# A change to a kernel

A Trainium2 kernel in Tile for eight cores. Each change is traced through the code before it is run; then its result is given, and at the end why.

## The inputs

From the reference program:

~~~python
kernel_name = 'mk_adaln_d1_jaxref_r8_700f6c'
~~~

The reference program's inputs, by name, type and shape, before any split over the cores:

~~~text
L0_attn_hidden_states: bfloat16 [4, 1024, 128]
L0_attn_Wqkv: bfloat16 [384, 128]
L0_attn_bqkv: bfloat16 [384]
L0_attn_Wd: bfloat16 [128, 128]
L0_attn_bd: bfloat16 [128]
L0_ffn_Wq: bfloat16 [512, 128]
L0_ffn_keys: bfloat16 [4, 128, 2, 64]
L0_ffn_down_embed: bfloat16 [2048, 128]
L0_ffn_up_embed: bfloat16 [2048, 128]
L0_ffn_Wg: bfloat16 [512, 128]
L0_ffn_Wu: bfloat16 [512, 128]
L0_ffn_Wd: bfloat16 [128, 512]
L0_c: bfloat16 [4, 128]
L0_wmod: bfloat16 [128, 768]
~~~

## The kernel

This version passes the check below.

~~~python
import math
import numpy as np
import ml_dtypes
import concourse.bass as bass
import concourse.tile as tile
from concourse import mybir
from concourse.kernels.custom_comms.mesh import tile_mesh_allgather_device, tile_mesh_alltoall_device
BF = mybir.dt.bfloat16
F32 = mybir.dt.float32
U32 = mybir.dt.uint32
Alu = mybir.AluOpType
Act = mybir.ActivationFunctionType
AX = mybir.AxisListType
GRP = [list(range(8))]
NF = 15
def input_shard_spec():
    return {}
def _consts():
    cols = {}
    parts = []
    pos = 0
    def put(name, arr):
        nonlocal pos
        a = np.zeros((128, arr.shape[1]), np.float32)
        a[: arr.shape[0]] = arr
        cols[name] = (pos, arr.shape[1])
        parts.append(a)
        pos += arr.shape[1]
    put("ident", np.eye(128))
    loc = np.arange(128) % 32
    put("maskL", (np.arange(32)[None] < loc[:, None]).astype(np.float32))
    put("bones", np.repeat(np.eye(4), 32, 0))
    put("eye32", (np.arange(32)[None] == loc[:, None]).astype(np.float32))
    put("iota", np.tile(np.arange(128, dtype=np.float32)[None], (128, 1)))
    put("oneB", np.stack([(np.arange(128) // 32 == b) for b in range(4)]).astype(np.float32))
    c14 = np.zeros((128, 4))
    c14[14::32, 2:4] = 1.0
    put("c14", c14)
    t = np.arange(1024, dtype=np.float32)
    C, S = np.cos(t), np.sin(t)
    Tq = np.zeros((128, 1024))
    Tk = np.zeros((128, 1024))
    sc = 8.0 ** -0.5
    for hh in range(4):
        o = 32 * hh
        Tq[o : o + 2] = C
        Tq[o + 2 : o + 8] = 1
        Tq[o + 8 : o + 10] = C
        Tq[o + 10] = -S
        Tq[o + 11] = S
        Tq[o + 12] = -S
        Tq[o + 13] = S
        Tk[o : o + 2] = C
        Tk[o + 2 : o + 8] = 1
        Tk[o + 8] = -S
        Tk[o + 9] = S
        Tk[o + 10 : o + 12] = C
        Tk[o + 12] = -S
        Tk[o + 13] = S
        Tk[o + 14] = 1
    put("Tq", Tq * sc)
    put("Tk", Tk)
    cb = np.concatenate(parts, 1)
    qf = list(range(8)) + [0, 1, 1, 0, 1, 0]
    kf = list(range(8)) + [1, 0, 0, 1, 1, 0]
    arr = np.zeros((2, 128, 576), np.float32)
    for half in range(2):
        for g in range(2):
            for hh in range(4):
                head = half * 8 + hh * 2 + g
                for f in range(14):
                    arr[half, head * 8 + qf[f], g * 128 + hh * 32 + f] = 1
                    arr[half, head * 8 + kf[f], 256 + g * 128 + hh * 32 + f] = 1
        for c in range(64):
            arr[half, half * 64 + c, 512 + c] = 1
    bf = ml_dtypes.bfloat16
    return cb.astype(bf), cols, arr.reshape(256, 576).astype(bf)
def kernel(tc, ins, outs):
    nc = tc.nc
    out = outs[0]
    x = ins["L0_attn_hidden_states"]
    cb_np, CC, arr_np = _consts()
    NCB = cb_np.shape[1]
    cbd = nc.inline_tensor(cb_np, name="cbtab")
    arrd = nc.inline_tensor(arr_np, name="arrtab")
    pid = nc.partition_id()
    bidx = pid // 2
    half = pid % 2
    def mm(o, l, r, start=True, stop=True, **k):
        return nc.tensor.matmul(o, l, r, start=start, stop=stop, skip_group_check=True, **k)
    sp_cm = tc.sbuf_pool(name="main", bufs=1)
    sp = sp_cm.__enter__()
    cb = sp.tile([128, NCB], BF, name="cb")
    arr = sp.tile([128, 576], BF, name="arr")
    wqkv = sp.tile([128, 3, 128], BF, name="wqkv")
    bqkv = sp.tile([128, 3], BF, name="bqkv")
    wmod = sp.tile([128, 768], BF, name="wmod")
    call = sp.tile([4, 128], BF, name="call")
    cown = sp.tile([128, 1], BF, name="cown")
    xres = sp.tile([128, 4, 128], BF, name="xres")
    wd_n = sp.tile([128, 128], BF, name="wd_n")
    bd = sp.tile([1, 128], BF, name="bd")
    rla = tc.sbuf_pool(name="rolla", bufs=2)
    ra = rla.__enter__()
    rl = tc.sbuf_pool(name="roll", bufs=2)
    rp = rl.__enter__()
    x_sb = rp.tile([128, 8, 128], BF, name="x_sb", tag="SW")
    xn = rp.tile([128, 8, 128], BF, name="xn", tag="SW")
    down_n = rp.tile([128, 16, 128], BF, name="down_n", tag="Q", bufs=1)
    stg = rp.tile([128, 32, 128], BF, name="stg", tag="Y", bufs=1)
    wq_n, keys_n, wg_n, wu_n, wdf_n = (stg[:, 4 * k : 4 * k + 4, :] for k in range(5))
    up_n = sp.tile([128, 16, 128], BF, name="up_n")
    def C(name, rows=128, a=0, n=None):
        p, w = CC[name]
        return cb[0:rows, p + a : p + a + (w if n is None else n)]
    c0 = CC["Tq"][0]
    nc.sync.dma_start(out=x_sb[:], in_=x[bass.ds(bidx, 1), :, :].rearrange("o (n p) d -> p (o n) d", p=128))
    nc.scalar.dma_start(out=cb[:, 0:c0], in_=cbd[:, 0:c0])
    nc.sync.dma_start(out=arr[:], in_=arrd[bass.ds(half * 128, 128), :])
    nc.scalar.dma_start(out=wqkv[:], in_=ins["L0_attn_Wqkv"].rearrange("(s p) d -> p s d", p=128))
    nc.sync.dma_start(out=cown[:], in_=ins["L0_c"][bass.ds(bidx, 1), :].rearrange("o p -> p o"))
    nc.scalar.dma_start(out=wmod[:], in_=ins["L0_wmod"][:, :])
    nc.sync.dma_start(out=bqkv[:], in_=ins["L0_attn_bqkv"].rearrange("(s p) -> p s", p=128))
    nc.scalar.dma_start(out=cb[:, c0:NCB], in_=cbd[:, c0:NCB])
    nc.sync.dma_start(out=call[:], in_=ins["L0_c"][:, :])
    nc.sync.dma_start(out=wd_n[:], in_=ins["L0_attn_Wd"][:, :])
    nc.sync.dma_start(out=bd[:], in_=ins["L0_attn_bd"].rearrange("(o d) -> o d", o=1))
    for t in range(4):
        nc.gpsimd.dma_start(out=xres[:, t, :], in_=x[:, bass.ds(pid * 32 + 256 * t, 32), :])
    wq = ins["L0_ffn_Wq"].rearrange("(p h n) d -> p n h d", p=2, h=4)
    nc.sync.dma_start(out=wq_n[0:64], in_=wq[0])
    nc.sync.dma_start(out=wq_n[64:128], in_=wq[1])
    nc.sync.dma_start(out=keys_n, in_=ins["L0_ffn_keys"].rearrange("h k p n -> k h (p n)"))
    nc.sync.dma_start(out=down_n[:], in_=ins["L0_ffn_down_embed"].rearrange("(a p) d -> p a d", p=128))
    nc.sync.dma_start(out=up_n[:], in_=ins["L0_ffn_up_embed"].rearrange("(a p) d -> p a d", p=128))
    nc.sync.dma_start(out=wg_n, in_=ins["L0_ffn_Wg"].rearrange("(a p) d -> p a d", p=128))
    nc.sync.dma_start(out=wu_n, in_=ins["L0_ffn_Wu"].rearrange("(a p) d -> p a d", p=128))
    nc.sync.dma_start(out=wdf_n, in_=ins["L0_ffn_Wd"].rearrange("d (n k) -> d n k", k=128))
    ident = C("ident")
    iota = C("iota")
    hT = sp.tile([128, 1024], BF, name="hT")
    QF = [sp.tile([128, 1024], BF, name=f"QF{g}") for g in range(2)]
    KF = [sp.tile([128, 1024], BF, name=f"KF{g}") for g in range(2)]
    AV = [sp.tile([128, 64], BF, name=f"AV{i}") for i in range(8)]
    Ep = sp.tile([128, 4, 8, 2, 32], BF, name="Ep")
    dInit = sp.tile([128, 8, 72], BF, name="dInit")
    ones = sp.tile([128, 1], BF, name="ones")
    nc.vector.memset(ones[:], 1.0)
    ones1 = sp.tile([1, 128], BF, name="ones1")
    nc.vector.memset(ones1[:], 1.0)
    nhalf = sp.tile([128, 8], F32, name="nhalf")
    nc.gpsimd.memset(nhalf[:], -0.5)
    send = [sp.tile([64, 8, 32], BF, name=f"send{t}") for t in range(4)]
    recv = [sp.tile([64, 8, 32], BF, name=f"recv{t}") for t in range(4)]
    modv = sp.tile([128, 2], F32, name="modv")
    MOD = sp.tile([128, 512], F32, name="MOD")
    wdT = sp.tile([64, 2, 128], BF, name="wdT")
    BIAS = sp.tile([128, 128], F32, name="BIAS")
    fl3 = lambda t: t.rearrange("p a b -> p (a b)")
    def silu_small(dst, src, shape, tagn):
        th = sp.tile(shape, F32, name="th" + tagn)
        nc.scalar.activation(th[:], src, Act.Tanh, scale=0.5)
        nc.vector.tensor_scalar(th[:], th[:], 1.0, 0.5, Alu.add, Alu.mult)
        nc.vector.tensor_tensor(dst, th[:], src, Alu.mult)
    pcm = tc.psum_pool(name="ps", bufs=1)
    pp = pcm.__enter__()
    state = {"att": True, "n": 0}
    def S4(nm="S"):
        return pp.tile([128, 4, 512], F32, name=nm, tag="S")
    def TF(nm="TF", shape=(128, 8, 64), dt=F32):
        return pp.tile(list(shape), dt, name=nm, tag="TF")
    def TU(nm="TU", shape=(128, 8, 32), dt=F32):
        return pp.tile(list(shape), dt, name=nm, tag="TU")
    def RAt(nm="RA", shape=(128, 128), dt=F32):
        return pp.tile(list(shape), dt, name=nm, tag="RA")
    def Wt(nm="w", shape=(128, 512), dt=F32):
        tag = "w"
        if not state["att"]:
            state["n"] += 1
            tag = ("w", "TF", "TU", "RA")[state["n"] % 4]
        return pp.tile(list(shape), dt, name=nm, tag=tag)
    scown = sp.tile([128, 1], BF, name="scown")
    st = sp.tile([128, 8, 6], F32, name="st")
    mv = sp.tile([128, 8, 2], F32, name="mv")
    rstd = sp.tile([128, 8], F32, name="rstd")
    WA = sp.tile([128, 576], BF, name="WA")
    BA = sp.tile([128, 4], F32, name="BA")
    prod = sp.tile([128, 2, 512], BF, name="prod")
    dE = sp.tile([128, 8, 8], F32, name="dE")
    Vs = sp.tile([128, 64, 8], F32, name="Vs")
    gate = {}
    def stats(c):
        ns = range(c * 4, c * 4 + 4)
        for n in ns:
            nc.vector.bn_stats(st[:, n, :], x_sb[:, n, :])
        for n in ns:
            nc.vector.bn_aggr(mv[:, n, :], st[:, n, :])
        r = slice(c * 4, c * 4 + 4)
        nc.vector.tensor_scalar(rstd[:, r], mv[:, r, 1], 1e-5, None, Alu.add)
        gate["pool"] = nc.gpsimd.tensor_tensor(rstd[:, r], rstd[:, r], nhalf[:, r], Alu.pow)
    stats(0)
    silu_small(scown[:], cown[:], [128, 1], "a")
    mps = TU("mps", (128, 2))
    mm(mps[:, 0:1], wmod[:, 0:128], scown[:])
    mm(mps[:, 1:2], wmod[:, 128:256], scown[:], start=False)
    nc.vector.tensor_copy(modv[:, 0:1], mps[:, 0:1])
    nc.vector.tensor_scalar(modv[:, 1:2], mps[:, 1:2], 1.0, None, Alu.add)
    wps = Wt("wps")
    mm(wps[:, 0:256], wqkv[:, 0, :], arr[:, 0:256])
    mm(wps[:, 256:512], wqkv[:, 1, :], arr[:, 256:512], start=False)
    nc.scalar.copy(WA[:, 0:512], wps[:])
    wps2 = Wt("wps2")
    mm(wps2[:, 0:64], wqkv[:, 2, :], arr[:, 512:576])
    nc.scalar.copy(WA[:, 512:576], wps2[:, 0:64])
    bps = RAt("bps")
    for o in range(4):
        mm(bps[:, o : o + 1], arr[:, o * 128 : o * 128 + 128], bqkv[:, o // 2 : o // 2 + 1], start=(o == 0))
    nc.vector.tensor_tensor(BA[:], bps[:, 0:4], C("c14"), Alu.add)
    stats(1)
    def lnorm(c):
        tp = (TF, TU)[c]("tp", (128, 512), BF)
        for n in range(c * 4, c * 4 + 4):
            gate["dve"] = nc.vector.tensor_scalar(xn[:, n, :], x_sb[:, n, :], mv[:, n, 0:1], rstd[:, n : n + 1], Alu.subtract, Alu.mult)
            gate["pe"] = nc.tensor.transpose(tp[:, (n % 4) * 128 : (n % 4) * 128 + 128], xn[:, n, :], ident)
        gate["act"] = nc.scalar.activation(hT[:, c * 512 : c * 512 + 512], tp[:], Act.Identity, bias=modv[:, 0:1], scale=modv[:, 1:2])
    def feats(c):
        cs = slice(c * 512, c * 512 + 512)
        fps = S4("fp")
        for g in range(2):
            for a, (F, T) in enumerate(((QF, "Tq"), (KF, "Tk"))):
                o = a * 2 + g
                fp = fps[:, o, :]
                mm(fp, WA[:, o * 128 : o * 128 + 128], hT[:, cs])
                if a == 0:
                    nc.vector.scalar_tensor_tensor(F[g][:, cs], fp, BA[:, o : o + 1], C(T)[:, cs], Alu.add, Alu.mult)
                else:
                    fa = rp.tile([128, 512], BF, name="fa")
                    nc.scalar.activation(fa[:], fp, Act.Identity, bias=BA[:, o : o + 1])
                    nc.vector.tensor_tensor(F[g][:, cs], fa[:], C(T)[:, cs], Alu.mult)
    def diagv(c):
        vp = TF("vp", (128, 4, 64))
        for n in range(4):
            mm(vp[:, n, :], hT[:, (c * 4 + n) * 128 : (c * 4 + n) * 128 + 128], WA[:, 512:576], start=(n == 0))
        dg = Wt("dg", (128, 32))
        for g in range(2):
            cs = slice(c * 512, c * 512 + 512)
            nc.vector.tensor_tensor(prod[:, g, :], QF[g][:, cs], KF[g][:, cs], Alu.mult)
            for i in range(4):
                k = i * 128
                mm(dg[:, i * 8 + g : i * 8 + 8 : 2], prod[:, g, k : k + 128], C("bones"), start=(g == 0 and i == 0))
        r = slice(c * 4, c * 4 + 4)
        nc.scalar.activation(fl3(dE[:, r, :]), dg[:], Act.Exp)
        nc.scalar.copy(fl3(Vs[:, c * 32 : c * 32 + 32, :]), fl3(vp[:]))
        nc.vector.tensor_tensor(
            dInit[:, r, 0:64].rearrange("p i (h c) -> p i h c", c=8),
            Vs[:, c * 32 : c * 32 + 32, :].rearrange("p (i h) c -> p i h c", i=4),
            dE[:, r, :].unsqueeze(3).to_broadcast([128, 4, 8, 8]),
            Alu.mult,
        )
    def packed(c):
        ep = S4("ep")
        for i in range(4):
            for g in range(2):
                for hh in range(4):
                    r = slice(32 * hh, 32 * hh + NF)
                    for s in range(4):
                        sl = slice((c * 4 + i) * 128 + 32 * s, (c * 4 + i) * 128 + 32 * s + 32)
                        o = (i * 2 + g) * 32
                        mm(ep[32 * s : 32 * s + 32, hh, o : o + 32], QF[g][r, sl], KF[g][r, sl], start=(i == 0 and g == 0))
        for hp in range(2):
            nc.scalar.activation(
                Ep[:, hp * 2 : hp * 2 + 2, c * 4 : c * 4 + 4].rearrange("p h b c d -> p h (b c d)"), ep[:, hp * 2 : hp * 2 + 2, 0:256], Act.Exp
            )
    ETs, TPs, done = {}, {}, set()
    def scores(i):
        ETs[i] = ET = ra.tile([128, i + 1, 8, 128], BF, name=f"ET{i}", tag=f"ET{i % 4}", bufs=1)
        qs = slice(i * 128, i * 128 + 128)
        for j0 in range(0, i + 1, 4):
            nj = min(4, i + 1 - j0)
            for g in range(2):
                s4 = S4("s_")
                for jj in range(nj):
                    for hh in range(4):
                        r = slice(32 * hh, 32 * hh + NF)
                        js = slice((j0 + jj) * 128, (j0 + jj) * 128 + 128)
                        mm(s4[:, hh, jj * 128 : jj * 128 + 128], KF[g][r, js], QF[g][r, qs], start=(jj == 0))
                for hh in range(4):
                    nc.scalar.activation(
                        ET[:, j0 : j0 + nj, hh * 2 + g, :], s4[:, hh, 0 : nj * 128].rearrange("p (j q) -> p j q", q=128), Act.Exp
                    )
                yield 1
        done.add(i)
    def tphase(i):
        while i not in done:
            yield 1
        ET = ETs[i]
        PT = (TF, TU)[i % 2]
        EpL = ra.tile([128, 4, 2, 32], BF, name="EpL")
        nc.gpsimd.tensor_tensor(
            EpL[:], Ep[:, :, i, :, :], C("maskL").unsqueeze(1).to_broadcast([128, 8, 32]).rearrange("p (a b) d -> p a b d", a=4), Alu.mult
        )
        dZ = ra.tile([128, 8], F32, name="dZ")
        nc.vector.reduce_sum(dZ[:], EpL[:].rearrange("p a b d -> p (a b) d"), axis=AX.X)
        nc.gpsimd.tensor_tensor(dInit[:, i, 64:72], dZ[:], dE[:, i, :], Alu.add)
        Z = PT("Z", (128, 8))
        mm(Z[:], ident, dInit[:, i, 64:72])
        for j in range(i):
            for h in range(8):
                mm(Z[:, h : h + 1], ET[:, j, h, :], ones[:, 0:1], start=False)
        for s in range(1, 4):
            for h in range(8):
                mm(Z[32 * s : 32 * s + 32, h : h + 1], ET[0 : 32 * s, i, h, 32 * s : 32 * s + 32], ones[0 : 32 * s, 0:1], start=False)
        yield 2
        Zi = ra.tile([128, 8], F32, name="Zi", bufs=4)
        nc.vector.reciprocal(Zi[:], Z[:])
        F = ra.tile([128, 8, 32], BF, name="F0")
        FT = ra.tile([128, 8, 32], BF, name="FT0")
        nc.gpsimd.tensor_tensor(F[:], EpL[:].rearrange("p a b d -> p (a b) d"), Zi[:].unsqueeze(2).to_broadcast([128, 8, 32]), Alu.mult)
        nc.vector.transpose(fl3(FT[:]), fl3(F[:]))
        FTT = ra.tile([128, 8, 64], BF, name="FTT1")
        nc.gpsimd.tensor_tensor(FTT[:, :, 32:64], FT[:], C("eye32").unsqueeze(1).to_broadcast([128, 8, 32]), Alu.add)
        NT, cur = FT, F
        for k in range(1, 6):
            lo, hi = (0 if k < 5 else 32), (32 if k == 1 else 64)
            pa = PT("pa", (128, 8, 64))
            for h in range(8):
                for s in range(4):
                    r = slice(32 * s, 32 * s + 32)
                    rhs = NT[r, h, :] if k == 1 else FTT[r, h, lo:hi]
                    mm(pa[r, h, lo:hi], cur[r, h, :], rhs, start=(h == 0))
            if k == 5:
                TT = ra.tile([128, 8, 32], BF, name="T5", bufs=4)
                nc.vector.tensor_tensor(TT[:], pa[:, :, 32:64], FTT[:, :, 32:64], Alu.add)
                break
            new = ra.tile([128, 8, 64], BF, name=f"FTT{k + 1}") if k > 1 else FTT
            nxt = ra.tile([128, 8, 32], BF, name=f"F{k}")
            nc.scalar.copy(new[:, :, 0:32], pa[:, :, 0:32])
            nc.vector.transpose(nxt[:], new[:, :, 0:32])
            if k > 1:
                nc.vector.tensor_tensor(new[:, :, 32:64], pa[:, :, 32:64], FTT[:, :, 32:64], Alu.add)
            FTT, cur = new, nxt
            yield 2
        TPs[i] = TT, Zi
        yield 1
    def chain(i):
        ET, (TT, Zi) = ETs[i], TPs[i]
        RA = RAt("RA", (128, 256))
        mm(RA[:, 0:64], ident, dInit[:, i, 0:64])
        for j in range(i):
            for h in range(8):
                mm(RA[:, h * 8 : h * 8 + 8], ET[:, j, h, :], AV[j][:, h * 8 : h * 8 + 8], start=False)
        for s in range(4):
            r = slice(32 * s, 32 * s + 32)
            if s:
                for h in range(8):
                    mm(RA[r, h * 8 : h * 8 + 8], ET[0 : 32 * s, i, h, 32 * s : 32 * s + 32], AV[i][0 : 32 * s, h * 8 : h * 8 + 8], start=False)
            R = ra.tile([128, 64], BF, name="R")
            nc.vector.tensor_tensor(
                R[r, :].rearrange("p (h c) -> p h c", c=8),
                RA[r, 0:64].rearrange("p (h c) -> p h c", c=8),
                Zi[r, :].unsqueeze(2).to_broadcast([32, 8, 8]),
                Alu.mult,
            )
            yield 1
            for h in range(8):
                mm(RA[r, 64 + h * 8 : 72 + h * 8], TT[r, h, :], R[r, h * 8 : h * 8 + 8], start=(h == 0))
            nc.vector.tensor_copy(AV[i][r, :], RA[r, 64:128])
            yield 1
        mm(RA[0:64, 128:256], AV[i][:], ident)
        nc.vector.tensor_copy(fl3(send[i // 2][:, (i % 2) * 4 : (i % 2) * 4 + 4, :]), RA[0:64, 128:256])
        if i % 2 == 1:
            tile_mesh_alltoall_device(tc, recv[i // 2][:], send[i // 2][:], replica_groups=GRP)
    def run(g):
        for _ in g:
            pass
    lnorm(0)
    feats(0)
    lnorm(1)
    packed(0)
    run(scores(0))
    diagv(0)
    run(tphase(0))
    keysT = sp.tile([128, 4, 128], BF, name="keysT")
    downT = sp.tile([128, 16, 128], BF, name="downT")
    wgT = sp.tile([128, 4, 128], BF, name="wgT")
    wuT = sp.tile([128, 4, 128], BF, name="wuT")
    wdfT = sp.tile([128, 4, 128], BF, name="wdfT")
    wdfull = sp.tile([128, 128], BF, name="wdfull")
    Wc = sp.tile([128, 1024], BF, name="Wc")
    bvb = sp.tile([128, 128], BF, name="bvb")
    xb = sp.tile([128, 4, 128], F32, name="xb")
    gaT, sbT, cbT, gbT = (MOD[:, k * 128 : k * 128 + 128] for k in range(4))
    def prep():
        sc4 = sp.tile([4, 128], F32, name="sc4")
        silu_small(sc4[:], call[:], [4, 128], "b")
        sc3 = sp.tile([4, 3, 128], BF, name="sc3")
        scr = sp.tile([4, 128], F32, name="scr")
        nc.vector.tensor_copy(sc3[:, 0, :], sc4[:])
        nc.vector.tensor_tensor(scr[:], sc4[:], sc3[:, 0, :], Alu.subtract)
        nc.vector.tensor_copy(sc3[:, 1, :], scr[:])
        nc.vector.tensor_tensor(scr[:], scr[:], sc3[:, 1, :], Alu.subtract)
        nc.vector.tensor_copy(sc3[:, 2, :], scr[:])
        tq = Wt("tq", (128, 3, 4), BF)
        for n in range(3):
            nc.tensor.transpose(tq[:, n, :], sc3[:, n, :], ident[0:4, 0:4])
        scT = sp.tile([128, 3, 4], BF, name="scT")
        nc.vector.tensor_copy(scT[:], tq[:])
        yield 1
        mods = sp.tile([4, 768], F32, name="mods")
        for c, (lo, hi) in enumerate(((0, 512), (512, 768))):
            m4 = Wt("m4")
            for n in range(3):
                mm(m4[0:4, 0 : hi - lo], scT[:, n, :], wmod[:, lo:hi], start=(n == 0), stop=(n == 2))
            nc.scalar.copy(mods[:, lo:hi], m4[0:4, 0 : hi - lo])
            yield 1
        mexp = sp.tile([4, 512], F32, name="mexp")
        mabs = sp.tile([4, 128], F32, name="mabs")
        sgn = sp.tile([4, 128], F32, name="sgn")
        for src, dst in ((256, 0), (640, 384)):
            nc.scalar.activation(mabs[:], mods[:, src : src + 128], Act.Abs)
            nc.gpsimd.tensor_scalar(sgn[:], mods[:, src : src + 128], 0.0, 2.0, Alu.is_ge, Alu.mult)
            nc.gpsimd.tensor_scalar(sgn[:], sgn[:], -1.0, None, Alu.add)
            nc.gpsimd.tensor_scalar(mabs[:], mabs[:], 0.25, None, Alu.max)
            nc.gpsimd.tensor_tensor(mexp[:, dst : dst + 128], sgn[:], mabs[:], Alu.mult)
        nc.gpsimd.tensor_copy(mexp[:, 128:256], mods[:, 384:512])
        nc.gpsimd.tensor_scalar(mexp[:, 256:384], mods[:, 512:640], 1.0, None, Alu.add)
        yield 3
        oneB = sp.tile([4, 128], F32, name="oneB")
        nc.gpsimd.tensor_copy(oneB[:], C("oneB", 4))
        me = Wt("me")
        mm(me[:], oneB[:], mexp[:])
        nc.scalar.copy(MOD[:], me[:])
        yield 1
        def tgrp(dst, srcs):
            t1 = Wt("t1", (128, 1024), BF)
            for n, sr in enumerate(srcs):
                nc.tensor.transpose(t1[:, n * 128 : n * 128 + 128], sr, ident)
            nc.scalar.copy(dst, t1[:, 0 : len(srcs) * 128])
        for a in range(4):
            tgrp(fl3(downT[:, a * 4 : a * 4 + 4, :]), [down_n[:, a * 4 + n, :] for n in range(4)])
            yield 1
        tgrp(fl3(keysT[:]), [keys_n[:, n, :] for n in range(4)])
        yield 1
        tgrp(fl3(wgT[:]), [wg_n[:, n, :] for n in range(4)])
        yield 1
        tgrp(fl3(wuT[:]), [wu_n[:, n, :] for n in range(4)])
        yield 1
        tgrp(fl3(wdfT[:]), [wdf_n[:, n, :] for n in range(4)])
        yield 1
        t1 = Wt("t1", (128, 1024), BF)
        nc.tensor.transpose(t1[:, 0:128], wd_n[:], ident)
        nc.tensor.transpose(t1[0:64, 128:256], wd_n[:, 0:64], ident)
        nc.tensor.transpose(t1[0:64, 256:384], wd_n[:, 64:128], ident)
        nc.scalar.copy(wdfull[:], t1[:, 0:128])
        nc.scalar.copy(fl3(wdT[:]), t1[0:64, 128:384])
        yield 1
        for p in range(2):
            wcp = Wt("wcp")
            for h in range(4):
                r = slice(64 * p, 64 * p + 64)
                mm(wcp[:, h * 128 : h * 128 + 128], wq_n[r, h, :], keysT[r, h, :], start=(h == 0))
            nc.scalar.copy(Wc[:, p * 512 : p * 512 + 512], wcp[:])
            yield 1
        nc.gpsimd.tensor_copy(bvb[:], bqkv[:, 2:3].to_broadcast([128, 128]))
        bp = Wt("bp")
        mm(bp[:, 0:128], bvb[:], wdfull[:], stop=False)
        mm(bp[:, 0:128], ones1[:], bd[:], start=False)
        nc.vector.tensor_tensor(BIAS[:], bp[:, 0:128], gaT, Alu.mult)
        nc.gpsimd.tensor_tensor(xb[:], xres[:], BIAS[:].unsqueeze(1).to_broadcast([128, 4, 128]), Alu.add)
        yield 1
    with tc.issue_after(gate["pool"].ins):
        iotaY = sp.tile([128, 128, 32], BF, name="iotaY")
        nc.gpsimd.tensor_copy(iotaY[:], iota.unsqueeze(2).to_broadcast([128, 128, 32]))
    def ffn(t):
        W = Wt
        tanh = t < 2
        xo = rp.tile([128, 128], F32, name="xo")
        rc = rp.tile([64, 2, 128], BF, name="rc")
        nc.gpsimd.tensor_copy(rc[:].rearrange("p h (b u) -> p h b u", u=32), recv[t][:].rearrange("p (b h) u -> p h b u", h=2))
        ap_ = W("ap_")
        for hf in range(2):
            mm(ap_[:, 0:128], rc[:, hf, :], wdT[:, hf, :], start=(hf == 0), stop=(hf == 1))
        nc.vector.tensor_tensor(xo[:], ap_[:, 0:128], gaT, Alu.mult)
        nc.vector.tensor_tensor(xo[:], xo[:], xb[:, t, :], Alu.add)
        st2 = rp.tile([128, 6], F32, name="st2")
        mv2 = rp.tile([128, 2], F32, name="mv2")
        rs2 = rp.tile([128, 1], F32, name="rs2")
        nc.vector.bn_stats(st2[:], xo[:])
        nc.vector.bn_aggr(mv2[:], st2[:])
        nc.vector.tensor_scalar(rs2[:], mv2[:, 1:2], 1e-5, None, Alu.add)
        nc.gpsimd.tensor_tensor(rs2[:], rs2[:], nhalf[:, 0:1], Alu.pow)
        hn = rp.tile([128, 128], F32, name="hn")
        nc.vector.tensor_scalar(hn[:], xo[:], mv2[:, 0:1], rs2[:], Alu.subtract, Alu.mult)
        nc.vector.tensor_tensor(hn[:], hn[:], cbT, Alu.mult)
        hb = rp.tile([128, 128], BF, name="hb")
        nc.vector.tensor_tensor(hb[:], hn[:], sbT, Alu.add)
        yield 4
        tps = W("tps", (128, 128), BF)
        nc.tensor.transpose(tps[:], hb[:], ident)
        h2 = rp.tile([128, 128], BF, name="h2")
        nc.vector.tensor_copy(h2[:], tps[:])
        yield 1
        vx = rp.tile([128, 8, 8], F32, name="vx")
        vi = rp.tile([128, 8, 8], U32, name="vi")
        for p in range(2):
            sim = W("sim")
            mm(sim[:], h2[:], Wc[:, p * 512 : p * 512 + 512])
            for q in range(4):
                nc.vector.max(vx[:, p * 4 + q, :], sim[:, q * 128 : q * 128 + 128])
            for q in range(4):
                nc.vector.max_index(vi[:, p * 4 + q, :], vx[:, p * 4 + q, :], sim[:, q * 128 : q * 128 + 128])
            yield 2
        vf = rp.tile([128, 8, 8], F32, name="vf")
        nc.gpsimd.tensor_copy(vf[:], vi[:])
        cand = rp.tile([128, 4, 8, 8], F32, name="cand")
        nc.vector.tensor_tensor(
            cand[:], vx[:, 0:4, :].unsqueeze(3).to_broadcast([128, 4, 8, 8]), vx[:, 4:8, :].unsqueeze(2).to_broadcast([128, 4, 8, 8]), Alu.add
        )
        top = rp.tile([128, 4, 8], F32, name="top")
        pk = rp.tile([128, 4, 8], U32, name="pk")
        for h in range(4):
            nc.vector.max(top[:, h, :], cand[:, h].rearrange("p a b -> p (a b)"))
        for h in range(4):
            nc.vector.max_index(pk[:, h, :], top[:, h, :], cand[:, h].rearrange("p a b -> p (a b)"))
        ij = rp.tile([128, 2, 32], U32, name="ij")
        pkf = pk[:].rearrange("p a b -> p (a b)")
        nc.vector.tensor_scalar(ij[:, 0], pkf, 3, None, Alu.logical_shift_right)
        nc.vector.tensor_scalar(ij[:, 1], pkf, 7, None, Alu.bitwise_and)
        ijf = rp.tile([128, 2, 32], F32, name="ijf")
        nc.gpsimd.tensor_copy(ijf[:], ij[:])
        oh = rp.tile([128, 64, 8], F32, name="oh")
        nc.vector.tensor_tensor(
            oh[:], fl3(ijf[:]).unsqueeze(2).to_broadcast([128, 64, 8]), iota[:, 0:8].unsqueeze(1).to_broadcast([128, 64, 8]), Alu.is_equal
        )
        nc.gpsimd.tensor_tensor(
            oh[:].rearrange("p (a k) i -> p a k i", a=8),
            oh[:].rearrange("p (a k) i -> p a k i", a=8),
            vf[:].unsqueeze(2).to_broadcast([128, 8, 8, 8]),
            Alu.mult,
        )
        pe = rp.tile([128, 4, 8], F32, name="pe")
        nc.vector.tensor_tensor(pe[:], top[:], top[:, :, 0:1].to_broadcast([128, 4, 8]), Alu.subtract)
        nc.scalar.activation(pe[:], pe[:], Act.Exp)
        ps = rp.tile([128, 4], F32, name="psm")
        nc.vector.reduce_sum(ps[:], pe[:], axis=AX.X)
        nc.vector.reciprocal(ps[:], ps[:])
        if tanh:
            nc.vector.tensor_scalar(ps[:], ps[:], 0.5, None, Alu.mult)
        VV = rp.tile([128, 3, 4, 8], BF, name="VV")
        nc.vector.tensor_tensor(VV[:, 2], pe[:], ps[:].unsqueeze(2).to_broadcast([128, 4, 8]), Alu.mult)
        ixy = rp.tile([128, 2, 32], F32, name="ixy")
        nc.vector.reduce_sum(fl3(ixy[:]), oh[:], axis=AX.X)
        big = rp.tile([128, 32], F32, name="big")
        nc.vector.tensor_scalar(big[:], ixy[:, 0], 16.0, 127.0, Alu.is_ge, Alu.mult)
        vfl = VV[:].rearrange("p a b c -> p a (b c)")
        nc.vector.tensor_tensor(vfl[:, 1], big[:], ixy[:, 1], Alu.max)
        nc.vector.tensor_scalar(vfl[:, 0], ixy[:, 0], 15.0, None, Alu.min)
        SW = rp.tile([128, 128, 16], BF, name="SW")
        for a in range(4):
            w_ = W("w_")
            for n in range(4):
                mm(w_[:, n * 128 : n * 128 + 128], downT[:, a * 4 + n, :], h2[:], start=(n == 0))
            swv = SW[:, :, a * 4 : a * 4 + 4].rearrange("p t x -> p x t")
            wv = w_[:].rearrange("p (b t) -> p b t", t=128)
            if tanh:
                th = rp.tile([128, 4, 128], BF, name="th")
                nc.scalar.activation(fl3(th[:]), w_[:], Act.Tanh, scale=0.5)
                nc.vector.scalar_tensor_tensor(swv, th[:], 1.0, wv, Alu.add, Alu.mult)
            else:
                nc.scalar.activation(swv, wv, Act.Silu)
            yield 1
        mg = W("mg")
        for n in range(4):
            mm(mg[:, n * 128 : n * 128 + 128], wgT[:, n, :], h2[:], start=(n == 0))
        sgt = rp.tile([128, 512], F32, name="sgt", bufs=1)
        if tanh:
            nc.scalar.activation(sgt[:], mg[:], Act.Tanh, scale=0.5)
            nc.vector.scalar_tensor_tensor(sgt[:], sgt[:], 1.0, mg[:], Alu.add, Alu.mult)
        else:
            nc.scalar.activation(sgt[:], mg[:], Act.Silu)
        yield 1
        mu = W("mu")
        for n in range(4):
            mm(mu[:, n * 128 : n * 128 + 128], wuT[:, n, :], h2[:], start=(n == 0))
        am = rp.tile([128, 4, 128], BF, name="am")
        nc.vector.scalar_tensor_tensor(fl3(am[:]), sgt[:], 0.5 if tanh else 1.0, mu[:], Alu.mult, Alu.mult)
        yield 1
        vt = W("vt")
        for t4 in range(4):
            for v in range(3):
                mm(vt[32 * t4 : 32 * t4 + 32, v * 32 : v * 32 + 32], vfl[:, v], ident[:, 32 * t4 : 32 * t4 + 32], start=(v == 0))
        vts = rp.tile([128, 3, 32], BF, name="vts")
        nc.vector.tensor_copy(fl3(vts[:]), vt[:, 0:96])
        X = rp.tile([128, 16, 32], BF, name="X")
        nc.vector.tensor_tensor(X[:], iotaY[:, 0:16, :], vts[:, 0].unsqueeze(1).to_broadcast([128, 16, 32]), Alu.is_equal)
        nc.vector.tensor_tensor(X[:], X[:], vts[:, 2].unsqueeze(1).to_broadcast([128, 16, 32]), Alu.mult)
        Y = rp.tile([128, 128, 32], BF, name="Y", bufs=1)
        for c in range(4):
            cs = slice(c * 32, c * 32 + 32)
            nc.vector.tensor_tensor(Y[:, cs, :], iotaY[:, cs, :], vts[:, 1].unsqueeze(1).to_broadcast([128, 32, 32]), Alu.is_equal)
        yield 4
        Q = rp.tile([128, 16, 128], BF, name="Q", bufs=1)
        for t4 in range(4):
            r = slice(32 * t4, 32 * t4 + 32)
            if state["att"]:
                G = W("G", (128, 32, 16))
            else:
                if t4 == 0:
                    g4 = S4("G4")
                G = g4[:, t4, :].rearrange("p (q x) -> p q x", x=16)
            for q in range(32):
                mm(G[:, q, :], Y[r, :, q], X[r, :, q], start=(q == 0))
            nc.vector.tensor_tensor(Q[:, :, r].rearrange("p x t -> p t x"), G[:, :, :], SW[:, r, :], Alu.mult)
            yield 1
        o_ = W("o_")
        for n in range(4):
            mm(o_[:, 0:128], am[:, n, :], wdfT[:, n, :], start=(n == 0), stop=False)
        for n in range(16):
            mm(o_[:, 0:128], Q[:, n, :], up_n[:, n, :], start=False, stop=(n == 15))
        fo = rp.tile([128, 128], F32, name="fo")
        nc.vector.tensor_tensor(fo[:], o_[:, 0:128], gbT, Alu.mult)
        ob = rp.tile([128, 128], BF, name="ob")
        nc.vector.tensor_tensor(ob[:], fo[:], xo[:], Alu.add)
        every = rp.tile([128, 8, 128], BF, name="every")
        tile_mesh_allgather_device(tc, every[:], ob[:], "R p f -> S p R f", replica_groups=GRP)
        for b in range(4):
            nc.sync.dma_start(out=out[b, 256 * t : 256 * t + 256, :].rearrange("(r u) d -> u r d", u=32), in_=every[32 * b : 32 * b + 32, :, :])
        yield 1
    class Lane:
        def __init__(self, gens):
            self.q, self.w = list(gens), 0
        def step(self):
            if self.w > 1:
                self.w -= 1
                return
            while self.q:
                try:
                    self.w = next(self.q[0])
                    return
                except StopIteration:
                    self.q.pop(0)
        def finish(self):
            while self.q:
                self.w = 0
                self.step()
    run(prep())
    feats(1)
    run(scores(1))
    run(tphase(1))
    packed(1)
    diagv(1)
    run(scores(2))
    with tc.manual_schedule(engines={mybir.EngineType.PE}):
        back = []
        tl = [Lane([]), Lane([])]
        tl[0].q.append(tphase(2))
        sl = Lane([])
        for i in range(8):
            if i + 3 < 8:
                sl.q.append(scores(i + 3))
                tl[(i + 3) % 2].q.append(tphase(i + 3))
            for _ in chain(i):
                tl[0].step()
                tl[1].step()
                sl.step()
                for l in back:
                    l.step()
            while i + 1 < 8 and i + 1 not in TPs:
                tl[0].step()
                tl[1].step()
                sl.step()
            if i in (1, 3, 5):
                lane = Lane([ffn(i // 2)])
                lane.w = 4
                back.append(lane)
    state["att"] = False
    for l in back:
        l.finish()
    run(ffn(3))
    for cm in (pcm, rl, rla, sp_cm):
        cm.__exit__(None, None, None)
~~~

## The check

Each version is built for the chip and then run in the instruction-level simulator with its race detector on. The run must end, and the outputs must be finite and agree with the reference within bounds. A version can fail by a data race, a semaphore race, a deadlock, NaN or inf, wrong values, a read of memory that it has not written, or a refusal by the build. The simulator fills memory that was never written with NaN and refuses most reads of bytes that still belong to an earlier tile. Tile gives a tile its slot at its first write; tiles of one tag take their slots in the order in which the code first writes them, while other ready work may be reordered; a deadlock over slots is found when the kernel is built.

## Change 1, to the kernel above

~~~diff
--- before.py
+++ after.py
@@ -229,6 +229,8 @@
         for g in range(2):
             for a, (F, T) in enumerate(((QF, "Tq"), (KF, "Tk"))):
                 o = a * 2 + g
+                if o != 0:
+                    yield 1
                 fp = fps[:, o, :]
                 mm(fp, WA[:, o * 128 : o * 128 + 128], hT[:, cs])
                 if a == 0:
@@ -238,9 +240,11 @@
                     nc.scalar.activation(fa[:], fp, Act.Identity, bias=BA[:, o : o + 1])
                     nc.vector.tensor_tensor(F[g][:, cs], fa[:], C(T)[:, cs], Alu.mult)
     def diagv(c):
-        vp = TF("vp", (128, 4, 64))
+        vp = Wt("vp", (128, 4, 64))
         for n in range(4):
             mm(vp[:, n, :], hT[:, (c * 4 + n) * 128 : (c * 4 + n) * 128 + 128], WA[:, 512:576], start=(n == 0))
+        nc.scalar.copy(fl3(Vs[:, c * 32 : c * 32 + 32, :]), fl3(vp[:]))
+        yield 1
         dg = Wt("dg", (128, 32))
         for g in range(2):
             cs = slice(c * 512, c * 512 + 512)
@@ -250,13 +254,13 @@
                 mm(dg[:, i * 8 + g : i * 8 + 8 : 2], prod[:, g, k : k + 128], C("bones"), start=(g == 0 and i == 0))
         r = slice(c * 4, c * 4 + 4)
         nc.scalar.activation(fl3(dE[:, r, :]), dg[:], Act.Exp)
-        nc.scalar.copy(fl3(Vs[:, c * 32 : c * 32 + 32, :]), fl3(vp[:]))
         nc.vector.tensor_tensor(
             dInit[:, r, 0:64].rearrange("p i (h c) -> p i h c", c=8),
             Vs[:, c * 32 : c * 32 + 32, :].rearrange("p (i h) c -> p i h c", i=4),
             dE[:, r, :].unsqueeze(3).to_broadcast([128, 4, 8, 8]),
             Alu.mult,
         )
+        yield 1
     def packed(c):
         ep = S4("ep")
         for i in range(4):
@@ -271,6 +275,7 @@
             nc.scalar.activation(
                 Ep[:, hp * 2 : hp * 2 + 2, c * 4 : c * 4 + 4].rearrange("p h b c d -> p h (b c d)"), ep[:, hp * 2 : hp * 2 + 2, 0:256], Act.Exp
             )
+        yield 1
     ETs, TPs, done = {}, {}, set()
     def scores(i):
         ETs[i] = ET = ra.tile([128, i + 1, 8, 128], BF, name=f"ET{i}", tag=f"ET{i % 4}", bufs=1)
@@ -288,7 +293,7 @@
                     nc.scalar.activation(
                         ET[:, j0 : j0 + nj, hh * 2 + g, :], s4[:, hh, 0 : nj * 128].rearrange("p (j q) -> p j q", q=128), Act.Exp
                     )
-                yield 1
+                yield 1 if nj < 3 else 3
         done.add(i)
     def tphase(i):
         while i not in done:
@@ -344,7 +349,7 @@
         yield 1
     def chain(i):
         ET, (TT, Zi) = ETs[i], TPs[i]
-        RA = RAt("RA", (128, 256))
+        RA = RAt("RA", (128, 128))
         mm(RA[:, 0:64], ident, dInit[:, i, 0:64])
         for j in range(i):
             for h in range(8):
@@ -366,20 +371,14 @@
                 mm(RA[r, 64 + h * 8 : 72 + h * 8], TT[r, h, :], R[r, h * 8 : h * 8 + 8], start=(h == 0))
             nc.vector.tensor_copy(AV[i][r, :], RA[r, 64:128])
             yield 1
-        mm(RA[0:64, 128:256], AV[i][:], ident)
-        nc.vector.tensor_copy(fl3(send[i // 2][:, (i % 2) * 4 : (i % 2) * 4 + 4, :]), RA[0:64, 128:256])
+        at = Wt("at")
+        mm(at[0:64, 0:128], AV[i][:], ident)
+        nc.vector.tensor_copy(fl3(send[i // 2][:, (i % 2) * 4 : (i % 2) * 4 + 4, :]), at[0:64, 0:128])
         if i % 2 == 1:
             tile_mesh_alltoall_device(tc, recv[i // 2][:], send[i // 2][:], replica_groups=GRP)
     def run(g):
         for _ in g:
             pass
-    lnorm(0)
-    feats(0)
-    lnorm(1)
-    packed(0)
-    run(scores(0))
-    diagv(0)
-    run(tphase(0))
     keysT = sp.tile([128, 4, 128], BF, name="keysT")
     downT = sp.tile([128, 16, 128], BF, name="downT")
     wgT = sp.tile([128, 4, 128], BF, name="wgT")
@@ -591,26 +590,34 @@
                 mm(vt[32 * t4 : 32 * t4 + 32, v * 32 : v * 32 + 32], vfl[:, v], ident[:, 32 * t4 : 32 * t4 + 32], start=(v == 0))
         vts = rp.tile([128, 3, 32], BF, name="vts")
         nc.vector.tensor_copy(fl3(vts[:]), vt[:, 0:96])
-        X = rp.tile([128, 16, 32], BF, name="X")
+        X = rp.tile([128, 16, 32], BF, name="X", bufs=1)
         nc.vector.tensor_tensor(X[:], iotaY[:, 0:16, :], vts[:, 0].unsqueeze(1).to_broadcast([128, 16, 32]), Alu.is_equal)
-        nc.vector.tensor_tensor(X[:], X[:], vts[:, 2].unsqueeze(1).to_broadcast([128, 16, 32]), Alu.mult)
+        pm = rp.tile([128, 4, 32], BF, name="pm")
+        nc.vector.tensor_tensor(pm[:], vts[:, 2].unsqueeze(1).to_broadcast([128, 4, 32]), C("bones").unsqueeze(2).to_broadcast([128, 4, 32]), Alu.mult)
+        XB = rp.tile([128, 4, 16, 32], BF, name="XB", bufs=1)
+        nc.vector.tensor_tensor(XB[:], X[:].unsqueeze(1).to_broadcast([128, 4, 16, 32]), pm[:].unsqueeze(2).to_broadcast([128, 4, 16, 32]), Alu.mult)
         Y = rp.tile([128, 128, 32], BF, name="Y", bufs=1)
         for c in range(4):
             cs = slice(c * 32, c * 32 + 32)
             nc.vector.tensor_tensor(Y[:, cs, :], iotaY[:, cs, :], vts[:, 1].unsqueeze(1).to_broadcast([128, 32, 32]), Alu.is_equal)
         yield 4
         Q = rp.tile([128, 16, 128], BF, name="Q", bufs=1)
-        for t4 in range(4):
-            r = slice(32 * t4, 32 * t4 + 32)
+        for u in range(4):
             if state["att"]:
-                G = W("G", (128, 32, 16))
+                G = W("G")[:]
             else:
-                if t4 == 0:
+                if u == 0:
                     g4 = S4("G4")
-                G = g4[:, t4, :].rearrange("p (q x) -> p q x", x=16)
-            for q in range(32):
-                mm(G[:, q, :], Y[r, :, q], X[r, :, q], start=(q == 0))
-            nc.vector.tensor_tensor(Q[:, :, r].rearrange("p x t -> p t x"), G[:, :, :], SW[:, r, :], Alu.mult)
+                G = g4[:, u, :]
+            for q in range(8):
+                mm(G[:, q * 64 : q * 64 + 64], Y[:, :, u * 8 + q], XB[:, :, :, u * 8 + q].rearrange("p a b -> p (a b)"), start=(q == 0))
+            ql = slice(u * 8, u * 8 + 8)
+            nc.vector.tensor_tensor(
+                Q[:].rearrange("p x (a q) -> p q a x", a=4)[:, ql],
+                G.rearrange("p (q a x) -> p q a x", a=4, x=16),
+                SW[:].rearrange("p (a q) x -> p q a x", a=4)[:, ql],
+                Alu.mult,
+            )
             yield 1
         o_ = W("o_")
         for n in range(4):
@@ -643,33 +650,46 @@
             while self.q:
                 self.w = 0
                 self.step()
-    run(prep())
-    feats(1)
-    run(scores(1))
-    run(tphase(1))
-    packed(1)
-    diagv(1)
-    run(scores(2))
+    def early():
+        yield from feats(1)
+        yield from scores(1)
+        yield from packed(1)
+        yield from scores(2)
+        yield from diagv(1)
     with tc.manual_schedule(engines={mybir.EngineType.PE}):
+        lnorm(0)
+        run(feats(0))
+        run(packed(0))
+        run(scores(0))
+        lnorm(1)
+        run(diagv(0))
+        tl = [Lane([tphase(0), tphase(2)]), Lane([tphase(1)])]
+        sl = [Lane([early()]), Lane([prep()])]
         back = []
-        tl = [Lane([]), Lane([])]
-        tl[0].q.append(tphase(2))
-        sl = Lane([])
+        while 0 not in TPs:
+            tl[0].step()
+            tl[1].step()
+            sl[0].step()
+            sl[1].step()
         for i in range(8):
             if i + 3 < 8:
-                sl.q.append(scores(i + 3))
+                sl[0].q.append(scores(i + 3))
                 tl[(i + 3) % 2].q.append(tphase(i + 3))
             for _ in chain(i):
                 tl[0].step()
                 tl[1].step()
-                sl.step()
+                sl[0].step()
+                sl[1].step()
                 for l in back:
                     l.step()
             while i + 1 < 8 and i + 1 not in TPs:
                 tl[0].step()
                 tl[1].step()
-                sl.step()
+                sl[0].step()
+                sl[1].step()
             if i in (1, 3, 5):
+                if i == 1:
+                    sl[1].finish()
                 lane = Lane([ffn(i // 2)])
                 lane.w = 4
                 back.append(lane)
~~~

### Trace

1. Hunks in order.
 - `feats` becomes a generator with three yields; `fps` (tag S, four banks) stays live across them.
 - `diagv`: `vp` moves from tag TF to tag w, the `Vs` copy moves up, and two yields are added.
 - `packed`: one yield at the end.
 - `scores`: yields 1 or 3.
 - `chain`: `RA` shrinks to 128 columns and the last product goes to `at = Wt("at")`.
 - The early `lnorm`/`feats` calls are removed.
 - `ffn`: new SBUF tiles `pm`, `XB`; `X` gets bufs=1; the G loop runs over `u` with 64-column matmuls.
 - `early()` is added; the PE manual schedule now covers the start; `sl` becomes two lanes, the second for `prep`.

2. Does every generator get consumed? `run(feats(0))`, `run(packed(0))`, `run(scores(0))` and `run(diagv(0))` drain theirs. `early` uses `yield from` for feats(1), scores(1), packed(1), scores(2) and diagv(1). `lnorm` has no yield and is called plainly. No generator is created and dropped.

3. PE order is now the text order, so a bufs=1 PSUM tag deadlocks if a second tile's first PE write comes before the first tile's last PE use. Tag S: `fps`, `ep` and `s4` before the end of attention are all in `sl[0]` or the drained start. `Lane.step` pops a generator only at StopIteration and `early` uses `yield from`, so feats(1) has issued all four `mm(fp, ...)` before scores(1) calls `S4("s_")`. `g4` comes only after `state["att"] = False`; by then TPs[7] exists, so scores(7) is done. Tag S is never interleaved.

4. Tag w: users are `wps` and `wps2` before the lanes, then `vp`, `dg`, `at`, prep's tiles and ffn's tiles, across several lanes. Is one held over a yield? `vp` has four matmuls, then `nc.scalar.copy(fl3(Vs...` and only then `yield 1`. `dg` is read by the Exp before the closing yield. In prep, `tq`, `m4`, `me`, `t1`, `wcp`, `bp` are each copied out before the next yield. `at` has one matmul and one copy with no yield between. In ffn each `sim` has its max and max_index before `yield 2`, and `G` is multiplied out before its yield. No hold crosses a yield.

5. Tags TF and TU: lnorm(0) uses TF, lnorm(1) uses TU, and both are read by the hT activation. Then tl[0] holds tphase(0), (2), (4), (6) on TF by `(TF, TU)[i % 2]`, and tl[1] holds the odd ones on TU. `Z` lives over `yield 2`, but its lane is sequential and `vp` no longer uses TF. Had `vp` stayed in TF, diagv(1) could have cut into tphase(0); the move to w closes that.

6. Tag RA: `bps`, then one `RA` per chain, chains running one after another. Columns 0:64 and 64:128 fit 128 columns. The start at h=0 on `RA[r, 64:...]` clears the bits of quadrant r only. `R[r]` has read that quadrant's 0:64 already, since the matmul takes `R`, and later s values add to other quadrants. By the Trainium skill's PSUM page the clear covers the bank times the written quadrants, so they keep their bits.

7. Are the main loop's reads preceded by writes in text order? tphase(0), (1), (2) read `Ep`, `dE`, `dInit` for blocks 0..3, from packed(0) and diagv(0), before the lanes. tphase(1) waits for `1 in done`. scores(1) and (2) read feature columns below 512, from feats(0). tphase(3) needs scores(3), queued behind the whole `early`. tphase(4) reads block 4, from packed(1) and diagv(1); scores(4) finishes only after `early`. Likewise feats(1) follows lnorm(1). No read precedes its write.

8. Can the tracing loops stall? `while 0 not in TPs` steps tl[0]; 0 is in `done`, so tphase(0) reaches `TPs[0]`. After chain(0), tphase(1) needs scores(1), stepped through sl[0]. The waits yield 1, so each lane is retried. Every loop ends.

9. ET slots: ET4 takes ET0's tag, and scores(4) is queued at i=1, after chain(0). ET7 is queued at i=4, after chain(3). `Zi` and `T5` have four slots: tphase(4) is also queued after chain(0). Roll tags with bufs=2 see at most one live tphase per lane, two lanes, first written in the order 0, 1, 2, since `done` grows in order. No PE use of a late tile precedes the release it needs.

10. prep against ffn: `downT`, `wdT`, `MOD`, `Wc` and `xb` must precede ffn(0). At i=1 `sl[1].finish()` runs before `ffn(0)` is built, and its body starts during chain(2). Q shares `down_n`'s slot and Y shares `stg`'s slot; prep's transposes and `wcp` come earlier in PE order, so both slots can be released. SW takes the slots of `x_sb` and `xn`, last used by lnorm(1).

11. Single-buffered `X`, `XB` across lanes: by Lane counts ffn's first part runs at step 4, vt/X/XB/Y at 19, G at 23..26, o_ at 27. ffn(1) starts 16 steps behind ffn(0) at the same rate, so its `G` (39) falls after ffn(0)'s last (26) in PE order. ffn(2) has only 16 steps in attention and stops before G, so `att` does not flip between u=0 and u=1 and `g4` is set at u=0.

12. The new G arithmetic. `vts[32*a+m, v, q]` holds candidate m of token 32a+q. `bones[p, a]` is 1 for p//32 == a, so `pm` keeps weight 2 in its own block, and `XB[p,a,x,q]` is the weighted one-hot there and zero elsewhere. For one q, Y (128 rows, 128 columns) against XB (128 rows, 64 columns) gives, at (y, a, x), the sum over block a only. This is the old row-block product for token 32a+q. Multiplying by 1 or 0 in bf16 adds no rounding.

13. Indices: q=0 writes columns 0:64 and q=7 writes 448:512, one bank; start at q=0 clears all four quadrants and later q overwrite clear columns. u=3, q=7 reads index 31, the last. XB's free strides are 512 for a and 32 for x, and 16*32 = 512, so `(a b)` merges. Q and SW views are [128, 32, 4, 16] cut to 8 in q; `(a q)` with a outer gives token 32a+q on both sides, matching G's `(q a x)`. Three free dims occur in `cand` too. G is the single PSUM input.

14. Legality and space: `pm` and `XB` operands are all bf16 SBUF from partition 0 with equal broadcast shapes. Growth is 4096 for XB, minus 1024 for X, plus 512 for `pm` twice: 3584 bytes. A rough sum is near 190 KiB against about 208 KiB usable, so outside the close range; the collective helpers' own buffers are not printed.

15. GPSIMD: `issue_after(gate["pool"].ins)` still sees stats(1)'s pow, since neither stats call moved. `iotaY` needs only `iota`. It is traced before `lnorm` and depends on nothing from it.

16. Weighing: no fault was met. The riskiest new access is the S and w tiles shared under fixed PE order by interleaved generators. For w it is closed because no hold crosses a yield, for S by the lane's sequential queue. The remaining doubt is the unseen handling of slots in a longer manual PE region. The forecast is a pass.

Verdict before the run: it passes the check (chance of passing: 86 in 100).

### Result

The version passed the check.

## Why change 1 passed

A near version deadlocked:

~~~text
concourse.bass_interp.DeadlockException: Deadlock detected!
Tile EpL_2021 (needed by I-2022, InstTensorTensor from kernel.py::304) is waiting for a slot of tag 'EpL' (without tag= or offset=, a tile's tag is its name) of pool 'rolla' (bufs=2); all of that tag's slots are held by EpL_1089, EpL_1417.
Tile vp_1074 (needed by I-1075, InstMatmult from kernel.py::90) is waiting for a slot of tag 'RA' of pool 'ps' (bufs=1); all of that tag's slots are held by RA_1001.
If the tiles on a line above must be live at the same time, raise bufs= for their tag or give some of them another tag.
[cut]
~~~

From that version to this one:

~~~diff
--- before.py
+++ after.py
@@ -241,7 +241,8 @@
                     nc.vector.tensor_tensor(F[g][:, cs], fa[:], C(T)[:, cs], Alu.mult)
     def diagv(c):
-        vp = RAt("vp", (128, 4, 64))
+        vp = Wt("vp", (128, 4, 64))
         for n in range(4):
             mm(vp[:, n, :], hT[:, (c * 4 + n) * 128 : (c * 4 + n) * 128 + 128], WA[:, 512:576], start=(n == 0))
+        nc.scalar.copy(fl3(Vs[:, c * 32 : c * 32 + 32, :]), fl3(vp[:]))
         yield 1
         dg = Wt("dg", (128, 32))
@@ -254,5 +255,4 @@
         r = slice(c * 4, c * 4 + 4)
         nc.scalar.activation(fl3(dE[:, r, :]), dg[:], Act.Exp)
-        nc.scalar.copy(fl3(Vs[:, c * 32 : c * 32 + 32, :]), fl3(vp[:]))
         nc.vector.tensor_tensor(
             dInit[:, r, 0:64].rearrange("p i (h c) -> p i h c", c=8),
@@ -665,14 +665,14 @@
         run(diagv(0))
         tl = [Lane([tphase(0), tphase(2)]), Lane([tphase(1)])]
-        sl = Lane([early(), prep()])
+        sl = [Lane([early()]), Lane([prep()])]
         back = []
         while 0 not in TPs:
             tl[0].step()
             tl[1].step()
-            sl.step()
-        sl = [sl, Lane([])]
+            sl[0].step()
+            sl[1].step()
         for i in range(8):
             if i + 3 < 8:
-                sl[1].q.append(scores(i + 3))
+                sl[0].q.append(scores(i + 3))
                 tl[(i + 3) % 2].q.append(tphase(i + 3))
             for _ in chain(i):
@@ -690,5 +690,5 @@
             if i in (1, 3, 5):
                 if i == 1:
-                    sl[0].finish()
+                    sl[1].finish()
                 lane = Lane([ffn(i // 2)])
                 lane.w = 4
~~~

The easiest place to break was the value tile of `diagv(1)`. PE now runs in text order and the `ps` tags have one slot. By the lane counts, `tphase(0)` sets `TPs[0]` on step 11. `early()` reaches `vp` on step 13, the second yield of `chain(0)`, whose `RA` stays live to its last `tensor_copy(AV[i][r, :], RA[r, 64:128])`.

The near version had `vp = RAt("vp", (128, 4, 64))`. Its `vp` matmul stands in PE order ahead of the matmuls that `chain(0)` still has to put into `RA`, yet needs RA's slot. The message says this: `vp_1074` waits for tag 'RA', held by `RA_1001`, a name only `chain` gives. The `EpL_2021` line is likely downstream.

Here `vp = Wt("vp", (128, 4, 64))` takes tag w, and `nc.scalar.copy(fl3(Vs[...` reads it before `yield 1`. No user of w is live over a yield, so whatever lane comes next finds the slot releasable. The regrouping of `sl` in the same diff leaves `vp` on step 13. Tag w without the early copy was not run; that copy is ScalarE work, outside the fixed PE order, so the message does not show that its place matters.

The rule comes from the code and the message: in a fixed PE order, every PE use of a one-slot tile must stand before the first PE write of a later tile of its tag.

On a chip. No chip run of this version is shown, and a pass in the simulator leaves that open.

The trace in hindsight. The forecast was right. Step 4 decided it: every w tile is read before its yield; step 6 adds that during attention tag RA now serves only `bps` and the chains. Steps 5 and 6 leave out that once `state["att"]` is False `Wt` also takes TF, TU and RA; that is after the last chain and outside the manual region. Step 5 is false in "diagv(1) could have cut into tphase(0)": `tphase(0)` sets `TPs[0]` on step 11 and `vp` comes on step 13, before `tphase(2)` writes `Z` on step 14. The recounts of step 11 (19, 23 to 26, 27, 39) and of step 14 (3584 bytes) hold. Step 14's "near 190 KiB" was a guess, with the collective helpers' buffers not printed. The result settles the doubts over space and over slots in the longer manual region.

To carry over. When generators are interleaved under a fixed PE order, list for each one-slot PSUM tag the tiles live across a yield, and check that no other lane can first write that tag meanwhile.
